# A change to a kernel

A Trainium2 kernel in raw Bass. Each change is traced through the code before it is run; then its result is given, and at the end why.

## The inputs

From the reference program:

~~~python
kernel_name = 'mk_decoder_preln_d1_seqx_r4_06ee3f'
~~~

The reference program's inputs, by name, type and shape:

~~~text
x: float32 [2, 1024, 256]
ctx_1024: float32 [2, 77, 256]
mask_BxS2_ik0: int32 [2, 77]
L0_attn_W_in: float32 [256, 4096]
L0_attn_b_in: float32 [4096]
L0_attn_W_out: float32 [1024, 256]
L0_attn_b_out: float32 [256]
L0_xattn_Wq: float32 [256, 256]
L0_xattn_bq: float32 [256]
L0_xattn_Wk: float32 [256, 256]
L0_xattn_bk: float32 [256]
L0_xattn_Wv: float32 [256, 256]
L0_xattn_bv: float32 [256]
L0_xattn_Wo: float32 [256, 256]
L0_xattn_bo: float32 [256]
L0_ffn_gate_w: float32 [8, 256]
L0_ffn_rms_w: float32 [256]
L0_ffn_W1: float32 [8, 704, 256]
L0_ffn_W2: float32 [8, 704, 256]
L0_ffn_W3: float32 [8, 256, 704]
~~~

## The kernel

This version passes the check below. Parts that the changes do not touch are left out, as marked.

~~~python
from contextlib import ExitStack
import concourse.bass as bass
from concourse import mybir
ALU = mybir.AluOpType
ACT = mybir.ActivationFunctionType
AX = mybir.AxisListType
F32 = mybir.dt.float32
F32R = mybir.dt.float32r
BF16 = mybir.dt.bfloat16
U32 = mybir.dt.uint32
P = 128
B, T, D = 2, 1024, 256
H, DH = 16, 64
DC = D // P
NT = B * T // P
SB = T // P
HALF = T // 2
G = B * H
# ... lines 19 to 26 left out
E, DE = 8, 704
NC = -(-DE // P)
DEH = DE // 2
ET = 2 * NT + E
NEG = -1e9
# ... lines 32 to 38 stand in the diff
    c[0:64, C_SEL:C_SEL + 2] = 0.25
    c[64:128, C_SEL + 34:C_SEL + 36] = 1.0
    c[0:64, C_SCALE] = -2.0
    c[64:128, C_SCALE] = 1.0
    c[[66, 67, 96, 97], C_ONE] = 1.0
    c[[65, 99], C_LO] = -1.0
    c[np.arange(P), C_HM + np.arange(P) // XD] = 1.0
    c[:, C_IOTA:C_IOTA + E] = np.arange(E)
    c[:, C_UNIT] = 1.0
    return c
def router_constants(np):
    c = np.zeros((P, R_W), np.float32)
    c[:, R_TRI:R_TRI + P] = np.triu(np.ones((P, P)), 1)
    c[:, R_ONES:R_ONES + P] = 1.0
    c[:, R_POS:R_POS + P] = np.arange(P)
    c[:, R_TILE:R_TILE + ET] = np.arange(ET)
    c[:, R_STEP:R_STEP + NT] = np.arange(NT) * P
    c[:, R_STEP] = -1.0
# ... lines 57 to 63 stand in the diff
        def sb(name, shape, dt=F32):
            return ctx.enter_context(nc.sbuf_tensor(name, shape, dt))
        def psum(name, shape, dt=F32):
            return ctx.enter_context(nc.psum_tensor(name, shape, dt))
        def sem(name):
            return ctx.enter_context(nc.semaphore(name))
        ps_s = psum("ps_s", [P, 2, T])
# ... lines 71 to 78 stand in the diff
        stats = sb("stats", [P, NT, 6])
        mean_var = sb("mean_var", [P, NT, 2])
        std = sb("std", [P, NT])
        rstd = sb("rstd", [P, NT])
# ... lines 83 to 87 left out
        qk = sb("qk", [P, T])
        qk_sq = sb("qk_sq", [P, T])
        qa = sb("qa", [P, T], F32R)
        ka = sb("ka", [P, T], F32R)
        qb = sb("qb", [96, T], F32R)
        kb = sb("kb", [96, T], F32R)
        norms = sb("norms", [P, T])
        norms_hi = sb("norms_hi", [P, T], F32R)
        vg = sb("vg", [P, 2, T])
        v_aug = sb("v_aug", [P, 2, SB, P])
        wts = sb("wts", [P, 2, SB, T])
        o_raw = sb("o_raw", [P, T])
        rinv = sb("rinv", [P, T])
        g_r = sb("g_r", [P, T])
        h_pair = sb("h_pair", [P, T])
# ... lines 103 to 105 left out
        ctx_sb = sb("ctx_sb", [P, DC, B * KC])
        b_qk_x = sb("b_qk_x", [P, 2 * DC])
        brow = sb("brow", [P, 4, D])
        mask_i = sb("mask_i", [P, B * KC], mybir.dt.int32)
        mask_f = sb("mask_f", [P, B, KC])
        k_raw = sb("k_raw", [P, B * DC, KC])
        k_blk = sb("k_blk", [P, B * DC, HPC, KC])
        v_x = sb("v_x", [KC, B, XH, XD + 1])
        gate_sb = sb("gate_sb", [P, DC, E])
# ... lines 115 to 133 left out
        gl = sb("gl", [P, NT, E])
        top = sb("top", [P, NT, 8])
        top_i = sb("top_i", [P, NT, 8], U32)
        top_f = sb("top_f", [P, NT, 2])
        pw = sb("pw", [P, 5, NT])
        w_full = sb("w_full", [P, 2, NT, E])
        eps_rms = sb("eps_rms", [P, 1])
        room = wts[:].rearrange("p a b t -> p (a b t)")
        room_at = [0]
        def take(n):
            room_at[0] += n
            return room[:, room_at[0] - n:room_at[0]]
        x_sb = take(NT * D).rearrange("p (n d) -> p n d", d=D)
# ... lines 147 to 149 left out
        w_at = room_at[0]
        W12, W3 = 2 * DC * DE, NC * D
        w12 = take(2 * W12).rearrange("p (s k c n) -> p s k c n", s=2, k=2, c=DC)
        w3_sb = take(2 * W3).rearrange("p (s n d) -> p s n d", s=2, n=NC)
        y_in = qk[:, 0:2 * D].rearrange("p (s d) -> p s d", s=2)
        y_tt = qk[:, 2 * D:4 * D].rearrange("p (s c t) -> p s c t", s=2, c=DC)
# ... lines 156 to 162 stand in the diff
        assert room_at[0] <= w_at
        room_at[0] = tile_at
        a17 = take((NT + 1) * E // 2).bitcast(BF16).rearrange("p (n e) -> p n e", e=E)
        sums = take(P).bitcast(BF16)
        over = take(E * NT).rearrange("p (e n) -> p e n", e=E)
        nt_e = take(E)
        ex_t = take(9 * E).rearrange("p (k e) -> p k e", e=E)
        starts = take(9)
        st128 = take(E)
        past = take(ET * (E - 1)).rearrange("p (i e) -> p i e", e=E - 1)
        tab_f = take(2 * ET + 10)
        base = take(NT * E).rearrange("p (n e) -> p n e", e=E)
        pick = take(NT * E).rearrange("p (n e) -> p n e", e=E)
        slot_f = take(2 * NT)
        hl_f = take(4 * NT)
        assert room_at[0] <= tile_at + H // 2 * D
# ... lines 179 to 187 stand in the diff
        tok_i = sb("tok_i", [P, ET], U32)
        tok_now = sb("tok_now", [P, 2], U32)
        names = ("x_in", "c_in", "stats_ok", "aggr_ok", "std_ok", "rstd_ok", "xn_ok", "tr_ok", "xnt_ok",
                 "w_in", "ws_ok", "xh_ok", "x2_in", "qk_proj", "vg_proj", "norm_mm", "v_turned", "s_ready", "av_done",
# ... lines 192 to 194 left out
                 "ht_in", "y_mm", "pt_mm", "xt_mm", "avx_mm", "q_mm", "ot_mm", "lg_mm", "out_mm", "yt_mm", "gl_mm",
                 "x1_ok", "st_ok", "mv_ok", "xn2_ok", "xnt2_ok", "ptd_ok", "den_ok", "o_ok", "qt_ok", "ot_ok", "l_ok",
                 "lmax_ok", "x2_ok", "st2_ok", "mv2_ok", "xin_ok", "y_ok", "yt_ok", "gl_ok", "yr_out",
                 "pta_ok", "lr1", "r1_ok", "lr2", "r2_ok", "ms_ok", "lr3", "r3_ok", "exp_ok",
# ... lines 199 to 205 stand in the diff
        xn = wts[:, 0, 0:4, :].rearrange("p a (b d) -> p (a b) d", d=D)
        block = ctx.enter_context(nc.Block())
        def rs_rows(par):
            return slice(64, 128) if par == 0 else slice(0, 64)
        def v_rows(par):
            return slice(0, 64) if par == 0 else slice(64, 128)
        @block.sync
        def _(sp):
            sp.dma_start(x_first, x.rearrange("b (n p) d -> p (b n) d", p=P)).then_inc(S_.x_in, 16)
# ... lines 215 to 226 left out
            def load_head(g, col):
                if not (isinstance(g, int) and g == 0):
                    sp.wait_ge(S_.ws_ok, 2 * g)
                src = w_in.rearrange("(c p) n -> p c n", p=P)[:, :, bass.ds(col, 4 * DH)]
                sp.dma_start(w_raw[:], src).then_inc(S_.w_in, 16)
            def store_pair(p):
                sp.wait_ge(S_.x_in, 16)
                sp.wait_ge(S_.h_ok, 2 * p + 2)
# ... lines 235 to 241 stand in the diff
                p0 = b * H // 2
                with sp.Fori(max(p0, 2), p0 + H // 2) as p:
                    for par in range(2):
# ... lines 245 to 248 left out
            sp.dma_start(x_sb, x.rearrange("b (n p) d -> p (b n) d", p=P)).then_inc(S_.x2_in, 16)
            sp.dma_start(rc, r_consts).then_inc(S_.rc_in, 16)
            sp.dma_start(w_o, w_out.rearrange("(q p) n -> p q n", p=P)).then_inc(S_.wo_in, 16)
            def load_tile(i):
                src = h_t.rearrange("(b q) p t -> b p q t", b=B)[bass.ds((i >> 3) & 1, 1), :, :, bass.ds((i & 7) * P, P)]
                sp.dma_start(h_tile, src.rearrange("b p q t -> p (b q) t")).then_inc(S_.ht_in, 16)
            def store_rows(i):
# ... lines 256 to 261 stand in the diff
                sp.dma_start(w3_sb[:, slot, 0:NC - 1], w3[bass.ds(e, 1), 0:(NC - 1) * P].rearrange(
                    "e (n p) d -> p (e n) d", p=P)).then_inc(S_.e_in, 16)
                sp.dma_start(w3_sb[0:DE - (NC - 1) * P, slot, NC - 1], w3[bass.ds(e, 1), (NC - 1) * P:DE].rearrange(
# ... lines 265 to 268 left out
            sp.wait_ge(S_.h_out, 16 * PAIRS // B)
# ... lines 270 to 276 left out
            with sp.Fori(4, NT) as i:
                store_rows(i - 4)
                sp.wait_ge(S_.x_in, 16)
# ... lines 280 to 286 left out
            with sp.Fori(1, E // 2) as e2:
                for slot in range(2):
                    used = sp.value_load(tab_i[0:1, bass.ds(2 * ET + 2 * e2 + slot - 1, 1)], min_val=1, max_val=ET)
                    sp.wait_ge(S_.x_in, 16)
# ... lines 291 to 301 stand in the diff
            for b in range(B):
                for c in range(DC):
                    for cc in range(DC):
                        pe.matmul(ps_o[:, (b * DC + c) * KC:(b * DC + c + 1) * KC], w_x_sb[:, 1, cc, c * P:(c + 1) * P],
                                  ctx_sb[:, cc, b * KC:(b + 1) * KC], start=cc == 0, stop=cc == DC - 1)
            for b in range(B):
                for cc in range(DC):
                    mm = pe.matmul(ps_o[0:KC, HALF + b * D:HALF + (b + 1) * D], ctx_sb[:, cc, b * KC:(b + 1) * KC],
# ... lines 310 to 312 left out
            for n in range(NT // 4):
                for c in range(DC):
# ... lines 315 to 317 left out
                    dst = ps_s[:, (k % 4) // 2, (k % 2) * 512:(k % 2) * 512 + 512]
# ... lines 319 to 322 left out
            def project(g, p, par, k):
                tok = ((p >> 3) & 1) * T
                for th in range(2):
                    parts = ((w_hi, xn_hi), (w_lo, xn_hi), (w_hi, xn_lo))
                    for n, (w, xn_part) in enumerate(parts):
                        for c in range(DC):
                            mm = pe.matmul(ps_p[:, th * HALF:(th + 1) * HALF], w[:, par, c, k * P:(k + 1) * P],
                                           xn_part[:, c, bass.ds(tok + th * HALF, HALF)],
                                           start=n == c == 0, stop=n == 2 and c == DC - 1)
                mm.then_inc((S_.qk_proj, S_.vg_proj)[k], 1)
            def project_qk(g, p, par, first):
                pe.wait_ge(S_.ws_ok, 2 * g + 2)
                if not first:
                    pe.wait_ge(S_.v_ok, g - 1)
                project(g, p, par, 0)
            def square_norms(g):
                pe.wait_ge(S_.qk_ok, g + 1)
                pe.wait_ge(S_.sq_ok, g + 1)
                for th in range(2):
                    mm = pe.matmul(ps_p[64:128, th * HALF:(th + 1) * HALF], cst[:, C_SEL:C_SEL + 64],
                                   qk_sq[:, th * HALF:(th + 1) * HALF], start=True, stop=True)
# ... lines 344 to 357 left out
            def distances(g, b, first):
# ... lines 359 to 525 left out
            rank = ps_s[:, 0, 0:(NT + 1) * E]
            a_flat = a17.rearrange("p n e -> p (n e)")
            pe.matmul(rank, sums[:, 0:P], a_flat, start=True, stop=True)
            for j in range(1, NT + 1):
                mm = pe.matmul(rank[:, j * E:], sums[:, P:2 * P], a_flat[:, 0:(NT + 1 - j) * E], start=False,
# ... lines 531 to 533 left out
            for r in range(2 * NT):
                mm = pe.matmul(ps_s[:, 0, 512:512 + 2 * ET], oh_lo[r // NT][:, r % NT],
                               oh_hi[r // NT][:, r % NT].rearrange("p j e -> p (j e)"), start=r == 0, stop=r == 2 * NT - 1)
            mm.then_inc(S_.tok_mm, 1)
            def turn_in(i, par, k):
                pe.wait_ge((S_.yg_even, S_.yg_odd)[par], 16 * (k + 1))
                if not (isinstance(i, int) and i == 0):
                    pe.wait_ge(S_.ytt_ok, i)
                for c in range(DC):
                    mm = pe.transpose(ps_o[:, c * P:(c + 1) * P], y_in[:, par, c * P:(c + 1) * P], ident)
                mm.then_inc(S_.yt2_mm, 1)
            def up_gate(i, par, j, slot, lead):
                if not lead:
                    pe.wait_ge(S_.hm_ok, 2 * i + j - 1)
                for k in range(2):
                    for c in range(DC):
                        mm = pe.matmul(ps_s[:, k, j * HALF:j * HALF + DEH], y_tt[:, par, c],
                                       w12[:, bass.ds(slot, 1), k, c, j * DEH:(j + 1) * DEH], start=c == 0, stop=c == DC - 1)
                mm.then_inc(S_.ug_mm, 1)
            def turn_h(i, par, lead):
                pe.wait_ge(S_.c_in, 256)
                pe.wait_ge(S_.hm_ok, 2 * i + 2)
                for n in range(NC):
                    m = min(P, DE - n * P)
                    if n == 0 and not lead:
                        pe.wait_ge(S_.hta_ok, i)
                    if n == 4 and not lead:
                        pe.wait_ge(S_.htd_ok, i)
# ... lines 562 to 565 left out
            def down(i, par, slot, lead):
                pe.wait_ge(S_.hta_ok, i + 1)
                pe.wait_ge(S_.htd_ok, i + 1)
                if not lead:
                    pe.wait_ge(S_.o_ok2, i)
                for n in range(NC):
                    m = min(P, DE - n * P)
                    mm = pe.matmul(ps_o[:, HALF:HALF + D], h_tt[0:m, par, n], w3_sb[0:m, bass.ds(slot, 1), n],
                                   start=n == 0, stop=n == NC - 1)
                mm.then_inc(S_.w3_mm, 1)
            def slot_of(i):
                return pe.value_load(tab_i[0:1, bass.ds(ET + i, 1)], min_val=0, max_val=1)
            def expert_tile(i, par, k, n, last=False):
                slot = slot_of(i)
                count = pe.value_load(tab_i[0:1, bass.ds(i, 1)], min_val=64, max_val=64 * E)
                pe.wait_ge(S_.e_in, count)
                pe.wait_ge(S_.ytt_ok, i + 1)
                up_gate(i, par, 0, slot, n == 0)
                if n >= 1:
                    turn_h(i - 1, 1 - par, n == 1)
                up_gate(i, par, 1, slot, n == 0)
                if not last:
                    turn_in(i + 1, 1 - par, k + par)
                if n >= 1:
                    down(i - 1, 1 - par, slot_of(i - 1), n == 1)
            pe.wait_ge(S_.tab_ok, 1)
            pe.wait_ge(S_.gl_ok, NT)
            pairs = pe.value_load(pairs_i[0:1, 0:1], min_val=NT - 2, max_val=ET // 2 - 2) + 2
# ... lines 594 to 599 stand in the diff
            expert_tile(2 * pairs - 2, 0, pairs - 1, 2)
            expert_tile(2 * pairs - 1, 1, pairs - 1, 2, last=True)
            turn_h(2 * pairs - 1, 1, False)
            down(2 * pairs - 1, 1, slot_of(2 * pairs - 1), False)
        @block.vector
        def _(dve):
            dve.memset(zeros, 0.0).then_inc(S_.zero_ok, 1)
# ... lines 607 to 611 left out
            dve.wait_ge(S_.x_in, 16)
# ... lines 613 to 622 left out
            for i in range(NT):
                bn = dve.tensor_scalar(xn[:, i, :], x_first[:, i, :], mean_var[:, i, 0:1], rstd[:, i:i + 1],
                                       ALU.subtract, ALU.mult)
            bn.then_inc(S_.xn_ok, 1)
            for k in range(NT // 4 * DC):
                n, c = k // DC, k % DC
                dve.wait_ge(S_.xh_ok, k + 1)
                dve.tensor_tensor(xn_lo[:, c, n * 512:(n + 1) * 512],
                                  ps_s[:, (k % 4) // 2, (k % 2) * 512:(k % 2) * 512 + 512],
                                  xn_hi[:, c, n * 512:(n + 1) * 512].bitcast(F32), ALU.subtract).then_inc(S_.xnt_ok, 1)
# ... lines 633 to 635 left out
            def copy_qk(g, p, par, first):
                dve.wait_ge(S_.qk_proj, g + 1)
                if not first:
                    dve.wait_ge(S_.hi2_ok, 2 * g)
                dve.tensor_scalar(qk[:], ps_p[:], b_qk[:, bass.ds(head_of(p, par), 1)], cst[:, C_SCALE:C_SCALE + 1],
                                  ALU.add, ALU.mult).then_inc(S_.qk_ok, 1)
            def split(g, first):
                if not first:
# ... lines 644 to 648 left out
                dve.tensor_tensor(qa[64:128], qk[0:64], qa[0:64], ALU.subtract)
                dve.tensor_tensor(kb[0:64], qk[64:128], ka[64:128], ALU.subtract)
            def copy_norms(g):
                dve.wait_ge(S_.norm_mm, g + 1)
                dve.tensor_scalar(norms[64:128], ps_p[64:128], cst[64:128, C_ONE:C_ONE + 1], None,
                                  ALU.add).then_inc(S_.norms_ok, 1)
                dve.wait_ge(S_.norms_ok, g + 1)
                dve.tensor_copy(norms_hi[64:128], norms[64:128]).then_inc(S_.norms_hi_ok, 1)
            def low_norms(g):
                dve.wait_ge(S_.norms_hi_ok, g + 1)
                dve.scalar_tensor_tensor(out=qb[64:96], in0=norms_hi[64:96].bitcast(F32), scalar=cst[64:96, C_LO:C_LO + 1],
                                         in1=norms[64:96], op0=ALU.mult, op1=ALU.add)
                dve.scalar_tensor_tensor(out=kb[64:96], in0=norms_hi[96:128].bitcast(F32), scalar=cst[96:128, C_LO:C_LO + 1],
                                         in1=norms[96:128], op0=ALU.mult, op1=ALU.add).then_inc(S_.split_ok, 1)
            def copy_vg(g, p, par, n):
# ... lines 664 to 666 left out
                dve.tensor_scalar(vg[:, par], ps_p[:], b_vg[:, bass.ds(head_of(p, par), 1)], None, ALU.add).then_inc(S_.vg_ok, 1)
# ... lines 668 to 671 left out
            def copy_values(g):
                dve.wait_ge(S_.av_done, g + 1)
                dve.tensor_copy(o_raw[:], ps_o[:]).then_inc(S_.oraw_ok, 1)
            def guard(g, par, b):
                dve.wait_ge(S_.s_ready, 8 * g + b + 1)
                dve.tensor_scalar(wts[:, par, b, :], ps_s[:, b % 2, :], 0.0, None, ALU.max).then_inc(S_.max_ok, 1)
            def gate(g, p, par, first):
                dve.wait_ge(S_.gr_ok, g + 1)
                if par == 0 and not first:
                    dve.wait_ge(S_.h_out, 16 * p)
                dve.tensor_tensor(h_pair[v_rows(par)], o_raw[v_rows(par)], g_r[64:128], ALU.mult).then_inc(S_.h_ok, 1)
# ... lines 683 to 699 left out
            def context():
                dve.tensor_scalar(mask_f[:].rearrange("p b k -> p (b k)"), mask_i[:], NEG, None, ALU.mult)
                dve.wait_ge(S_.kv_mm, 1)
                for b in range(B):
                    for c in range(DC):
                        kk = dve.tensor_scalar(k_raw[:, b * DC + c], ps_o[:, (b * DC + c) * KC:(b * DC + c + 1) * KC],
                                               b_qk_x[:, DC + c:DC + c + 1], None, ALU.add)
                kk.then_inc(S_.k_ok, 1)
                dve.wait_ge(S_.k_ok, 1)
                for bc in range(B * DC):
                    dve.tensor_tensor(k_blk[:, bc], k_raw[:, bc].unsqueeze(1).broadcast_to([P, HPC, KC]),
                                      cst[:, C_HM:C_HM + HPC].unsqueeze(2).broadcast_to([P, HPC, KC]), ALU.mult)
                for b in range(B):
                    vv = dve.tensor_tensor(v_x[:, b, :, 0:XD], ps_o[0:KC, HALF + b * D:HALF + (b + 1) * D].rearrange("p (h d) -> p h d", d=XD),
                                           brow[0:KC, 1].rearrange("p (h d) -> p h d", d=XD), ALU.add)
                vv.then_inc(S_.kv_ok, 1)
            copy_qk(0, 0, 0, True)
            split(0, True)
            copy_norms(0)
# ... lines 719 to 725 stand in the diff
            with dve.Fori(2, PAIRS - 1) as p:
                head(2 * p, p, 0, 2)
                head(2 * p + 1, p, 1, 2)
# ... lines 729 to 735 left out
            dve.tensor_tensor(x_sb, x_sb, brow[:, 0:1].broadcast_to([P, NT, D]), ALU.add).then_inc(S_.xb_ok, 1)
            copy_values(G - 1)
            bank_a, bank_b, bank_x = ps_o[:, 0:512], ps_o[:, 512:1024], ps_s[:, 1, 512:1024]
            def xt(i):
                return x_sb[:, bass.ds(i, 1), :].rearrange("p a d -> p (a d)")
            def residual(i, n):
# ... lines 742 to 746 left out
                dve.tensor_tensor(x1s[:], xt(i), bank_a[:, 0:D], ALU.add).then_inc(S_.x1_ok, 1)
# ... lines 748 to 754 left out
            def norm_x(i, n):
# ... lines 756 to 759 left out
                dve.tensor_scalar(xn2, x1s[:], mv2[:, 0, 0:1], r2[:, 0:1], ALU.subtract, ALU.mult).then_inc(S_.xn2_ok, 1)
# ... lines 761 to 763 left out
            def copy_q(i):
                dve.wait_ge(S_.q_mm, i + 1)
                for c in range(DC):
                    q = dve.tensor_scalar(q_t[:, c], bank_b[:, c * P:(c + 1) * P], b_qk_x[:, c:c + 1], XD ** -0.5, ALU.add, ALU.mult)
                q.then_inc(S_.qt_ok, 1)
            def mask_max(i, n):
# ... lines 770 to 772 left out
                m = mask_f[:, bass.ds((i >> 3) & 1, 1), :]
                for bank, h, heads in LBANKS:
                    at = (bank % 2) * HALF
                    q = dve.tensor_tensor(lg[:, h:h + heads, :],
                                          ps_s[:, bank // 2, at:at + heads * KC].rearrange("p (h k) -> p h k", k=KC),
                                          m.broadcast_to([P, heads, KC]), ALU.add)
# ... lines 779 to 783 left out
            def probs_t(i, k, n):
# ... lines 785 to 787 left out
                dve.tensor_copy(p_t[:, HPB * k:HPB * (k + 1), :].rearrange("p h t -> p (h t)"),
                                ps_p[0:KC, HALF:2 * HALF]).then_inc(S_.ptd_ok, 1)
            def divide(i):
# ... lines 791 to 794 left out
                dve.tensor_tensor(o_x, av[:, :, 0:XD], den[:].unsqueeze(2).broadcast_to([P, XH, XD]), ALU.mult).then_inc(S_.o_ok, 1)
# ... lines 796 to 798 left out
            def residual2(i, n):
                dve.wait_ge(S_.out_mm, i + 1)
                if n >= 1:
                    dve.wait_ge(S_.base_ok, i)
                dve.wait_ge(S_.x1b_ok, i + 1)
                dve.tensor_tensor(x2s[:], xt(i), bank_x[:, 0:D], ALU.add).then_inc(S_.x2_ok, 1)
# ... lines 805 to 810 left out
            def norm_x2(i, n):
                dve.wait_ge(S_.r2_ok, i + 1)
                if n >= 1:
                    dve.wait_ge(S_.base_ok, i)
                dve.tensor_scalar(xin, x2s[:], mv2[:, 1, 0:1], r2[:, 1:2], ALU.subtract, ALU.mult).then_inc(S_.xin_ok, 1)
            def expert_in(i, n):
# ... lines 817 to 819 left out
                dve.scalar_tensor_tensor(out=y_n, in0=xin, scalar=r2[:, 2:3], in1=brow[:, 3], op0=ALU.mult,
                                         op1=ALU.mult).then_inc(S_.y_ok, 1)
# ... lines 822 to 824 left out
            def copy_gates(i):
                dve.wait_ge(S_.gl_mm, i + 1)
                dve.tensor_copy(gl[:, bass.ds(i, 1), :].rearrange("p a e -> p (a e)"), bank_b[:, 0:E]).then_inc(S_.gl_ok, 1)
# ... lines 828 to 872 left out
            dve.tensor_tensor(pw[:, 0], top[:, :, 1], top[:, :, 0], ALU.subtract).then_inc(S_.dlt_ok, 1)
# ... lines 874 to 879 left out
            dve.tensor_scalar(pw[:, 2], pw[:, 1], 1.0, None, ALU.add).then_inc(S_.pw_ok, 1)
            dve.wait_ge(S_.pw_ok, 1)
            dve.reciprocal(pw[:, 3], pw[:, 2]).then_inc(S_.pw_ok, 1)
            dve.wait_ge(S_.pw_ok, 2)
            dve.tensor_tensor(pw[:, 4], pw[:, 3], pw[:, 1], ALU.mult).then_inc(S_.pw_ok, 1)
# ... lines 885 to 892 left out
            dve.tensor_copy(sums, rc[:, R_TRI:R_ONES + P])
            dve.tensor_tensor(a17[:, 0:NT], w_full[:, 0], w_full[:, 1], ALU.add).then_inc(S_.a_ok, 1)
            dve.wait_ge(S_.rc_in, 16)
            dve.wait_ge(S_.rank_mm, 1)
            dve.tensor_tensor(over, ps_s[:, 0, NT * E:(NT + 1) * E].unsqueeze(2).broadcast_to([P, E, NT]),
                              rc[:, R_STEP:R_STEP + NT].unsqueeze(1).broadcast_to([P, E, NT]), ALU.is_gt).then_inc(S_.rt_ok, 1)
            dve.wait_ge(S_.rt_ok, 1)
            dve.tensor_reduce(nt_e, over, AX.X, ALU.add).then_inc(S_.rt_ok, 1)
            dve.wait_ge(S_.rt_ok, 2)
            dve.tensor_tensor(ex_t, nt_e.unsqueeze(1).broadcast_to([P, 9, E]),
                              rc[:, R_EXCL:R_EXCL + 9 * E].rearrange("p (k e) -> p k e", e=E), ALU.mult).then_inc(S_.rt_ok, 1)
            dve.wait_ge(S_.rt_ok, 3)
            dve.tensor_reduce(starts, ex_t, AX.X, ALU.add).then_inc(S_.rt_ok, 1)
            dve.wait_ge(S_.rt_ok, 4)
            dve.tensor_scalar(st128, starts[:, 0:E], float(P), None, ALU.mult).then_inc(S_.rt_ok, 1)
            dve.tensor_tensor(past, rc[:, R_TILE:R_TILE + ET].unsqueeze(2).broadcast_to([P, ET, E - 1]),
                              starts[:, 1:E].unsqueeze(1).broadcast_to([P, ET, E - 1]), ALU.is_ge).then_inc(S_.rt_ok, 1)
            dve.wait_ge(S_.rt_ok, 5)
            dve.tensor_tensor(base, ps_s[:, 0, 0:NT * E].rearrange("p (n e) -> p n e", e=E),
                              st128.unsqueeze(1).broadcast_to([P, NT, E]), ALU.add).then_inc(S_.rt_ok, 1)
            dve.wait_ge(S_.rt_ok, 7)
            dve.tensor_reduce(tab_f[:, 0:ET], past, AX.X, ALU.add).then_inc(S_.rt_ok, 1)
            dve.tensor_tensor(pick, w_full[:, 0], base, ALU.mult).then_inc(S_.rt_ok, 1)
            dve.wait_ge(S_.rt_ok, 9)
            dve.tensor_scalar(tab_f[:, 0:ET], tab_f[:, 0:ET], 1.0, 64.0, ALU.add, ALU.mult)
            dve.tensor_tensor(past, past, rc[:, R_SIGN:R_SIGN + E - 1].unsqueeze(1).broadcast_to([P, ET, E - 1]), ALU.mult)
            dve.tensor_reduce(slot_f[:, 0:NT], pick, AX.X, ALU.add).then_inc(S_.rt_ok, 1)
            dve.wait_ge(S_.rt_ok, 10)
            dve.tensor_reduce(tab_f[:, ET:2 * ET], past, AX.X, ALU.add)
            dve.tensor_copy(tab_f[:, 2 * ET:2 * ET + 9], starts)
            dve.tensor_scalar(tab_f[:, 2 * ET + 9:], starts[:, E:E + 1], -3.0, None, ALU.add)
            dve.tensor_tensor(pick, w_full[:, 1], base, ALU.mult).then_inc(S_.rt_ok, 1)
            dve.wait_ge(S_.rt_ok, 11)
            dve.tensor_reduce(slot_f[:, NT:], pick, AX.X, ALU.add).then_inc(S_.rt_ok, 1)
            dve.tensor_copy(tab_i[:], tab_f).then_inc(S_.rt_ok, 1)
            dve.wait_ge(S_.rt_ok, 13)
            dve.tensor_scalar(pairs_i[:], tab_i[:, 2 * ET + 9:], 1, None, ALU.logical_shift_right).then_inc(S_.tab_ok, 1)
            dve.tensor_copy(slot_i[:], slot_f).then_inc(S_.slot_ok, 1)
            dve.wait_ge(S_.slot_ok, 1)
            dve.tensor_scalar(hl_i[:, 0:2 * NT], slot_i[:], P.bit_length() - 1, None, ALU.logical_shift_right)
            dve.tensor_scalar(hl_i[:, 2 * NT:], slot_i[:], P - 1, None, ALU.bitwise_and).then_inc(S_.hl_ok, 1)
            dve.wait_ge(S_.hl_ok, 1)
            dve.tensor_copy(hl_f, hl_i[:]).then_inc(S_.hl_ok, 1)
            dve.wait_ge(S_.hl_ok, 2)
            for k in range(2):
                q = dve.tensor_tensor(oh_hi[k][:, :, 0], rc[:, R_TILE:R_TILE + ET].unsqueeze(1).broadcast_to([P, NT, ET]),
                                      hl_f[:, k * NT:(k + 1) * NT].unsqueeze(2).broadcast_to([P, NT, ET]), ALU.is_equal)
            q.then_inc(S_.hl_ok, 1)
            for k in range(2):
                dve.tensor_tensor(oh_lo[k], rc[:, R_POS:R_POS + P].unsqueeze(1).broadcast_to([P, NT, P]),
                                  hl_f[:, (2 + k) * NT:(3 + k) * NT].unsqueeze(2).broadcast_to([P, NT, P]), ALU.is_equal)
            dve.wait_ge(S_.hl_ok, 3)
            for k in range(2):
                dve.tensor_tensor(oh_hi[k][:, :, 1], oh_hi[k][:, :, 0],
                                  rc[:, R_TOK:R_TOK + NT].unsqueeze(2).broadcast_to([P, NT, ET]), ALU.mult)
# ... lines 948 to 956 stand in the diff
                    dve.wait_ge(S_.ug_mm, 2 * i - 2)
                dve.tensor_copy(y_tt[:, par].rearrange("p c t -> p (c t)"), ps_o[:, 0:D]).then_inc(S_.ytt_ok, 1)
            def gated(i, par, j, n):
# ... lines 960 to 962 left out
                t = slice(j * DEH, (j + 1) * DEH)
                dve.tensor_tensor(h_sb[:, par, t], s_up[:, t], ps_s[:, 1, j * HALF:j * HALF + DEH], ALU.mult).then_inc(S_.hm_ok, 1)
            def copy_h(i, par, n):
                dve.wait_ge(S_.th_b, i + 1)
                if n >= 2:
                    dve.wait_ge(S_.w3_mm, i - 1)
                m = DE - (NC - 1) * P
                dve.tensor_copy(h_tt[:, par, 4], ps_p[:, 4 * P:5 * P])
                dve.tensor_copy(h_tt[0:m, par, 5], ps_p[0:m, 5 * P:6 * P]).then_inc(S_.htd_ok, 1)
            def expert_tile(i, par, n, last=False):
                gated(i, par, 0, n)
                if n >= 1:
                    copy_h(i - 1, 1 - par, n - 1)
# ... lines 976 to 984 stand in the diff
            pairs = dve.value_load(pairs_i[0:1, 0:1], min_val=NT - 2, max_val=ET // 2 - 2) + 2
            with dve.Fori(2, pairs - 1) as k:
                expert_tile(2 * k, 0, 3)
                expert_tile(2 * k + 1, 1, 3)
# ... lines 989 to 1009 stand in the diff
            act.wait_ge(S_.aggr_ok, 1)
            act.activation(std[:], mean_var[:, :, 1], ACT.Sqrt, bias=eps_ln[:, 0:1]).then_inc(S_.std_ok, 1)
            for k in range(NT // 4 * DC):
                n, c = k // DC, k % DC
                act.wait_ge(S_.tr_ok, k + 1)
                act.activation(xn_hi[:, c, n * 512:(n + 1) * 512], ps_s[:, (k % 4) // 2, (k % 2) * 512:(k % 2) * 512 + 512],
                               ACT.Copy).then_inc(S_.xh_ok, 1)
            def chunk(par, c):
                return wts[:, par, 2 * c:2 * c + 2, :].rearrange("p b t -> p (b t)")
            def rows(g, par, first):
                act.wait_ge(S_.oraw_ok, g + 1)
                if not first:
                    act.wait_ge(S_.gr_ok, g)
                act.activation(rinv[64:128], o_raw[rs_rows(par)], ACT.Ln, bias=eps_d[rs_rows(par), 0:1]).then_inc(S_.rln_ok, 1)
                act.wait_ge(S_.rln_ok, g + 1)
                act.activation(rinv[64:128], rinv[64:128], ACT.Exp, scale=-1.0).then_inc(S_.r_ok, 1)
            def head(g, par, n):
# ... lines 1027 to 1033 left out
                def exp(c):
                    act.wait_ge(S_.ln_ok, 4 * g + c + 1)
                    act.activation(chunk(par, c), chunk(par, c), ACT.Exp, scale=-2.0).then_inc(S_.w_ok, 1)
# ... lines 1037 to 1047 left out
            with act.Fori(1, PAIRS) as p:
# ... lines 1049 to 1051 left out
            def probs_t(i, k, n):
# ... lines 1053 to 1055 left out
                act.activation(p_t[:, HPB * k:HPB * (k + 1), :].rearrange("p h t -> p (h t)"), ps_p[0:KC, 0:HALF],
                               ACT.Copy).then_inc(S_.pta_ok, 1)
            def rstd_of(i, src, dst, scale, eps, logged, ready):
                act.activation(dst, src, ACT.Ln, bias=eps[:, 0:1], scale=scale).then_inc(logged, 1)
                act.wait_ge(logged, i + 1)
                act.activation(dst, dst, ACT.Exp, scale=-0.5).then_inc(ready, 1)
# ... lines 1062 to 1089 left out
            with act.Fori(4, NT) as t:
# ... lines 1091 to 1094 left out
            act.activation(pw[:, 1], pw[:, 0], ACT.Exp).then_inc(S_.pe_ok, 1)
            def silu(i, j, n):
# ... lines 1097 to 1099 left out
                act.activation(s_up[:, j * DEH:(j + 1) * DEH], ps_s[:, 0, j * HALF:j * HALF + DEH],
                               ACT.Silu).then_inc(S_.silu_ok, 1)
            def copy_h(i, par, n):
                act.wait_ge(S_.th_a, i + 1)
                if n >= 2:
                    act.wait_ge(S_.w3_mm, i - 1)
                act.activation(h_tt[:, par, 0:4].rearrange("p n t -> p (n t)"), ps_p[:, 0:4 * P], ACT.Copy).then_inc(S_.hta_ok, 1)
            def copy_out(i, par, k, n):
# ... lines 1108 to 1114 stand in the diff
                    copy_h(i - 1, 1 - par, n - 1)
                silu(i, 1, n)
                if n >= 1:
                    copy_out(i - 1, 1 - par, k if par else k - 1, n - 1)
# ... lines 1119 to 1123 left out
            pairs = act.value_load(pairs_i[0:1, 0:1], min_val=NT - 2, max_val=ET // 2 - 2) + 2
            with act.Fori(2, pairs) as k:
                expert_tile(2 * k, 0, k, 3)
                expert_tile(2 * k + 1, 1, k, 3)
            copy_h(2 * pairs - 1, 1, 3)
            copy_out(2 * pairs - 1, 1, pairs - 1, 3)
        @block.gpsimd
        def _(pool):
            unit = cst[:, C_UNIT:C_UNIT + 1].broadcast_to([P, T])
            def split_w(g, par, before, n):
# ... lines 1134 to 1139 left out
                pool.tensor_tensor(hi, raw, unit[:, 0:DC * 4 * DH], ALU.mult).then_inc(S_.ws_ok, 1)
                pool.wait_ge(S_.ws_ok, 2 * g + 1)
                pool.tensor_tensor(lo, raw, hi.bitcast(F32), ALU.subtract).then_inc(S_.ws_ok, 1)
            def squares(g, first, before):
                pool.wait_ge(S_.qk_ok, g + 1)
                pool.wait_ge(*before)
                if not first:
                    pool.wait_ge(S_.norm_mm, g)
                pool.tensor_tensor(qk_sq[:], qk[:], qk[:], ALU.mult).then_inc(S_.sq_ok, 1)
            def gate_rows(g, par, first, before):
                pool.wait_ge(*before)
                pool.wait_ge(S_.r_ok, g + 1)
                if not first:
                    pool.wait_ge(S_.h_ok, g)
                pool.tensor_tensor(g_r[64:128], vg[64:128, par], rinv[64:128], ALU.mult).then_inc(S_.gr_ok, 1)
            def high(g, first, before):
                pool.wait_ge(*before)
                if not first:
                    pool.wait_ge(S_.s_ready, 8 * g)
                pool.tensor_tensor(qb[0:64], qk[0:64], unit[0:64], ALU.mult).then_inc(S_.hi2_ok, 1)
                pool.wait_ge(S_.hi2_ok, 2 * g + 1)
                pool.tensor_tensor(ka[0:64], qk[64:128], unit[64:128], ALU.mult).then_inc(S_.hi2_ok, 1)
# ... lines 1162 to 1174 left out
            with pool.Fori(2, PAIRS - 1) as p:
# ... lines 1176 to 1184 left out
            def step(t, s1=True, s2=True, s4=True):
                if s4:
                    i = t - 3
                    x2 = x_sb[:, bass.ds(i, 1), :].rearrange("p a d -> p (a d)")
                    pool.wait_ge(S_.xin_ok, i + 1)
                    pool.tensor_tensor(x2, x2s[:], xin, ALU.add).then_inc(S_.base_ok, 1)
                if s2:
                    pool.wait_ge(S_.lmax_ok, t)
                    pool.tensor_tensor(lg, lg, lmax[:].unsqueeze(2).broadcast_to([P, XH, KC]), ALU.subtract).then_inc(S_.sub_ok, 1)
                if s1:
                    x1 = x_sb[:, bass.ds(t, 1), :].rearrange("p a d -> p (a d)")
                    pool.wait_ge(S_.xn2_ok, t + 1)
                    pool.tensor_tensor(x1, x1s[:], brow[:, 2], ALU.add).then_inc(S_.x1b_ok, 1)
            for t in range(4):
                step(t, s2=t >= 1, s4=t >= 3)
            with pool.Fori(4, NT) as t:
                step(t)
            for t in range(NT, NT + 3):
                step(t, s1=False, s2=t <= NT)
            def fetch(k, par, n):
# ... lines 1205 to 1211 stand in the diff
                pool.tensor_copy(tok_now[:, par:par + 1], tok_i[:, bass.ds(i, 1)]).then_inc(now, 1)
                pool.wait_ge(S_.slot_ok, 1)
# ... lines 1214 to 1242 stand in the diff
    import numpy as np
    import concourse.bacc as bacc
    from concourse.bass_utils import run_bass_kernel_spmd
    a = np.asarray
    laid_out = {
        "x": a(x),
        "ctx_t": a(ctx_1024).transpose(2, 0, 1).reshape(D, B * KC),
        "mask": a(mask_BxS2_ik0).reshape(1, B * KC),
# ... lines 1251 to 1253 left out
        "w_x": np.stack([a(w).T for w in (L0_xattn_Wq, L0_xattn_Wk, L0_xattn_Wv, L0_xattn_Wo)]),
        "b_cols": np.concatenate([a(b).reshape(DC, P).T for b in (L0_xattn_bq, L0_xattn_bk)], axis=1),
        "rows_in": np.stack([a(b) for b in (L0_attn_b_out, L0_xattn_bv, L0_xattn_bo, L0_ffn_rms_w)]),
        "gate_w": a(L0_ffn_gate_w).T,
# ... lines 1258 to 1260 left out
        "consts": constants(np),
        "r_consts": router_constants(np),
    }
    nc = bacc.Bacc("TRN2", target_bir_lowering=False, num_devices=1)
    laid_out = {n: np.ascontiguousarray(v) for n, v in laid_out.items()}
    args = [nc.dram_tensor(f"in_{n}", v.shape, mybir.dt.from_np(v.dtype), kind="ExternalInput").ap() for n, v in laid_out.items()]
    out = nc.dram_tensor("out_y", (B, T, D), F32, kind="ExternalOutput").ap()
# ... lines 1268 to 1270 left out
~~~

## The check

Each version is built for the chip and then run in the instruction-level simulator with its race detector on. The run must end, and the outputs must be finite and agree with the reference within bounds. A version can fail by a data race, a semaphore race, a deadlock, NaN or inf, wrong values, a read of memory that it has not written, or a refusal by the build. The simulator fills memory that was never written with NaN and refuses most reads of bytes that still belong to an earlier tile.

## Change 1, to the kernel above

~~~diff
--- before.py
+++ after.py
@@ -32,7 +32,8 @@
 C_ID, C_SEL, C_SCALE, C_ONE, C_LO, C_HM, C_IOTA, C_UNIT, C_W = 0, 128, 192, 193, 194, 195, 203, 211, 212
 R_TRI, R_ONES, R_POS, R_TILE, R_STEP, R_EXCL, R_SIGN, R_TOK = 0, P, 2 * P, 3 * P, 3 * P + ET, 3 * P + ET + NT, 3 * P + ET + NT + 9 * E, 3 * P + ET + NT + 10 * E
 R_LANE = R_TOK + NT
-R_W = R_LANE + 1
+R_PAD = R_LANE + 1
+R_W = R_PAD + 1
 def constants(np):
     c = np.zeros((P, C_W), np.float32)
     c[:, C_ID:C_ID + P] = np.eye(P)
@@ -57,7 +58,8 @@
     c[:, R_EXCL:R_EXCL + 9 * E] = np.tril(np.ones((9, E)), -1).reshape(-1)
     c[:, R_SIGN:R_SIGN + E - 1] = [(-1) ** k for k in range(E - 1)]
     c[:, R_TOK:R_TOK + NT] = np.arange(NT)
-    c[:, R_LANE] = np.arange(P)
+    c[:, R_LANE] = np.arange(P) + 1
+    c[:, R_PAD] = np.arange(P) + NT * P + 1
     return c
 def program(nc, x, ctx_t, mask, w_in, b_in, w_out, w_x, b_cols, rows_in, gate_w, w1, w2, w3, consts, r_consts, out):
     with ExitStack() as ctx:
@@ -71,8 +73,8 @@
         ps_o = psum("ps_o", [P, T])
         ps_p = psum("ps_p", [P, T])
         h_t = nc.dram_tensor("h_t", [PAIRS, P, T], F32, kind="Internal").ap()
-        y_rows = nc.dram_tensor("y_rows", [NT * P, D], F32, kind="Internal").ap()
-        o_rows = nc.dram_tensor("o_rows", [ET * P, D], F32, kind="Internal").ap()
+        y_rows = nc.dram_tensor("y_rows", [NT * P + P, D], F32, kind="Internal").ap()
+        acc = nc.dram_tensor("acc", [NT * P + P, D], F32, kind="Internal").ap()
         cst = sb("cst", [P, C_W])
         xn_hi = sb("xn_hi", [P, DC, B * T], F32R)
         xn_lo = sb("xn_lo", [P, DC, B * T], F32R)
@@ -156,7 +158,7 @@
         s_up = rinv[:, 0:DE]
         o_sb = norms[:, 0:2 * D].rearrange("p (s d) -> p s d", s=2)
         x_first = wts[:, 1, 0:4, :].rearrange("p a (b d) -> p (a b) d", d=D)
-        zeros = wts[:, 1, 4:4 + E * D // T, :].rearrange("p a (b d) -> p (a b) d", d=D)
+        zeros = wts[:, 1, 4, 0:D]
         room_at[0] = tile_at
         w_o = take(H // 2 * D).rearrange("p (q n) -> p q n", n=D)
         rc = take(R_W)
@@ -179,9 +181,12 @@
         flat = (v_aug[:].rearrange("p a b t -> p (a b t)"), vg[:].rearrange("p a t -> p (a t)"))
         oh_lo = [v[:, 0:NT * P // 2].bitcast(BF16).rearrange("p (n s) -> p n s", s=P) for v in flat]
         oh_hi = [v[:, 0:NT * ET].bitcast(BF16).rearrange("p (n j e) -> p n j e", j=2, e=ET) for v in (norms, qk)]
-        o_tok = room[:, w_at:w_at + 2 * NT * D].rearrange("p (k n d) -> p k n d", k=2, n=NT)
+        oh_w = [v[:, 0:3 * NT * ET // 2].bitcast(BF16).rearrange("p (j n e) -> p j n e", j=3, e=ET) for v in (o_raw, g_r)]
+        w_parts = sb("w_parts", [P, 3, 2 * NT], BF16)
+        w_rest = sb("w_rest", [P, 2, 2 * NT])
+        w_slot = sb("w_slot", [P, ET])
+        tok_put = sb("tok_put", [P, 2], U32)
         pairs_i = sb("pairs_i", [P, 1], mybir.dt.int32)
-        slot_n = sb("slot_n", [P, 2 * NT], U32)
         tab_i = sb("tab_i", [P, 2 * ET + 10], mybir.dt.int32)
         slot_i = sb("slot_i", [P, 2 * NT], U32)
         hl_i = sb("hl_i", [P, 4 * NT], U32)
@@ -199,7 +204,7 @@
                  "x1b_ok", "sub_ok", "base_ok", "top_ok", "topi_ok", "topf_ok", "dlt_ok", "pe_ok", "pw_ok", "wf_ok",
                  "rc_in", "oh_ok", "a_ok", "rank_mm", "rt_ok", "tab_ok", "slot_ok", "hl_ok", "oh2_ok", "tok_mm", "tok_ok",
                  "e_in", "now_first", "now_even", "now_odd", "yg_even", "yg_odd", "yt2_mm", "ytt_ok", "ug_mm", "silu_ok", "hm_ok", "th_a", "th_b",
-                 "hta_ok", "htd_ok", "w3_mm", "o_ok2", "os_even", "os_odd", "og0", "og1", "og2", "og3", "zero_ok", "zero_out", "slotn_ok", "acc_ok", "sum_ok", "done")
+                 "hta_ok", "htd_ok", "w3_mm", "o_ok2", "os_even", "os_odd", "put_first", "put_even", "put_odd", "zero_ok", "zero_out", "ab_out", "wp_ok", "ohw_ok", "wslot_mm", "wslot_ok", "done")
         s = {n: sem(n) for n in names}
         S_ = type("Sems", (), s)
         ident = cst[:, C_ID:C_ID + P]
@@ -235,7 +240,8 @@
                 sp.dma_start(h_t[bass.ds(p, 1)].rearrange("a p t -> p (a t)"), h_pair[:]).then_inc(S_.h_out, 16)
             load_head(0, 0)
             sp.wait_ge(S_.zero_ok, 1)
-            sp.dma_start(o_rows[2 * NT * P:].rearrange("(n p) d -> p n d", p=P), zeros).then_inc(S_.zero_out, 16)
+            sp.dma_start(y_rows[NT * P:], zeros).then_inc(S_.zero_out, 16)
+            sp.dma_start(acc[NT * P:], zeros).then_inc(S_.zero_out, 16)
             for g in range(1, 4):
                 load_head(g, g * 4 * DH)
             for b in range(B):
@@ -256,6 +262,9 @@
                 sp.wait_ge(S_.x_in, 16)
                 sp.wait_ge(S_.y_ok, i + 1)
                 sp.dma_start(y_rows[bass.ds(i * P, P)], y_n).then_inc(S_.yr_out, 16)
+                sp.wait_ge(S_.base_ok, i + 1)
+                base_rows = x_sb[:, bass.ds(i, 1), :].rearrange("p a d -> p (a d)")
+                sp.dma_start(acc[bass.ds(i * P, P)], base_rows).then_inc(S_.ab_out, 16)
             def load_expert(e, slot):
                 for k, w in enumerate((w1, w2)):
                     sp.dma_start(w12[:, slot, k], w[bass.ds(e, 1)].rearrange("e (c p) n -> p (e c) n", p=P)).then_inc(S_.e_in, 16)
@@ -291,11 +300,12 @@
                     sp.wait_ge(S_.e_in, 64 * (2 * e2 + slot))
                     sp.wait_ge(S_.w3_mm, used)
                     load_expert(2 * e2 + slot, slot)
-            for k in range(4):
-                t = slice(k * NT // 4, (k + 1) * NT // 4)
-                sp.wait_ge(S_.acc_ok, k + 1)
-                sp.dma_start(out.rearrange("b (n p) d -> p (b n) d", p=P)[:, t], x_sb[:, t]).then_inc(S_.done, 16)
-            sp.wait_ge(S_.done, 64)
+            pairs = sp.value_load(pairs_i[0:1, 0:1], min_val=NT - 2, max_val=ET // 2 - 2) + 2
+            sp.wait_ge(S_.os_even, pairs * 16)
+            sp.wait_ge(S_.os_odd, pairs * 16)
+            sp.dma_start(out.rearrange("b (e r) d -> (b e) (r d)", e=P // B),
+                         acc[0:NT * P].rearrange("(e r) d -> e (r d)", e=P)).then_inc(S_.done, 16)
+            sp.wait_ge(S_.done, 16)
         @block.tensor
         def _(pe):
             pe.wait_ge(S_.c_in, 256)
@@ -594,6 +604,12 @@
             turn_in(0, 0, 0)
             expert_tile(0, 0, 0, 0)
             expert_tile(1, 1, 0, 1)
+            for k in range(2):
+                pe.wait_ge(S_.ohw_ok, k + 1)
+                for n in range(NT):
+                    mm = pe.matmul(ps_o[:, 256:256 + 3 * ET], oh_lo[k][:, n], oh_w[k][:, :, n],
+                                   start=k == n == 0, stop=k == 1 and n == NT - 1)
+            mm.then_inc(S_.wslot_mm, 1)
             with pe.Fori(1, pairs - 1) as k:
                 expert_tile(2 * k, 0, k, 2)
                 expert_tile(2 * k + 1, 1, k, 2)
@@ -719,7 +735,7 @@
             low_norms(0)
             context()
             head(0, 0, 0, 0)
-            dve.wait_ge(S_.zero_out, 16)
+            dve.wait_ge(S_.zero_out, 32)
             head(1, 0, 1, 1)
             head(2, 1, 0, 2)
             head(3, 1, 1, 2)
@@ -948,9 +964,43 @@
                 q = dve.tensor_scalar(oh_hi[k][:, :, 0], oh_hi[k][:, :, 0], rc[:, R_LANE:R_LANE + 1], None, ALU.mult)
             q.then_inc(S_.oh2_ok, 1)
             dve.wait_ge(S_.tok_mm, 1)
-            dve.tensor_scalar(tab_f[:, 0:ET], ps_s[:, 0, 512 + ET:512 + 2 * ET], float(P), None, ALU.mult).then_inc(S_.tok_ok, 1)
+            dve.tensor_scalar(tab_f[:, 0:ET], ps_s[:, 0, 512 + ET:512 + 2 * ET], float(P), -1.0, ALU.mult, ALU.add)
+            dve.tensor_scalar(tab_f[:, ET:2 * ET], ps_s[:, 0, 512:512 + ET], 0.0, rc[:, R_PAD:R_PAD + 1],
+                              ALU.is_equal, ALU.mult).then_inc(S_.tok_ok, 1)
             dve.wait_ge(S_.tok_ok, 1)
+            dve.tensor_tensor(tab_f[:, 0:ET], tab_f[:, 0:ET], tab_f[:, ET:2 * ET], ALU.add).then_inc(S_.tok_ok, 1)
+            dve.wait_ge(S_.tok_ok, 2)
             dve.tensor_tensor(tok_i[:], tab_f[:, 0:ET], ps_s[:, 0, 512:512 + ET], ALU.add).then_inc(S_.tok_ok, 1)
+            w_all = pw[:, 3:5].rearrange("p k n -> p (k n)")
+            dve.wait_ge(S_.pw_ok, 3)
+            dve.tensor_copy(w_parts[:, 0], w_all).then_inc(S_.wp_ok, 1)
+            dve.wait_ge(S_.wp_ok, 1)
+            dve.tensor_tensor(w_rest[:, 0], w_all, w_parts[:, 0], ALU.subtract).then_inc(S_.wp_ok, 1)
+            dve.wait_ge(S_.wp_ok, 2)
+            dve.tensor_copy(w_parts[:, 1], w_rest[:, 0]).then_inc(S_.wp_ok, 1)
+            dve.wait_ge(S_.wp_ok, 3)
+            dve.tensor_tensor(w_parts[:, 2], w_rest[:, 0], w_parts[:, 1], ALU.subtract).then_inc(S_.wp_ok, 1)
+            def weigh_slots(k):
+                dve.wait_ge(S_.hl_ok, 2)
+                one_hot = oh_w[k][:, 0]
+                dve.tensor_tensor(one_hot, rc[:, R_TILE:R_TILE + ET].unsqueeze(1).broadcast_to([P, NT, ET]),
+                                  hl_f[:, k * NT:(k + 1) * NT].unsqueeze(2).broadcast_to([P, NT, ET]),
+                                  ALU.is_equal).then_inc(S_.wp_ok, 1)
+                dve.wait_ge(S_.wp_ok, 5 + 2 * k)
+                for j in (1, 2):
+                    q = dve.tensor_tensor(oh_w[k][:, j], one_hot,
+                                          w_parts[:, j, k * NT:(k + 1) * NT].unsqueeze(2).broadcast_to([P, NT, ET]), ALU.mult)
+                q.then_inc(S_.wp_ok, 1)
+                dve.wait_ge(S_.wp_ok, 6 + 2 * k)
+                dve.tensor_tensor(one_hot, one_hot, w_parts[:, 0, k * NT:(k + 1) * NT].unsqueeze(2).broadcast_to([P, NT, ET]),
+                                  ALU.mult).then_inc(S_.ohw_ok, 1)
+            def read_slot_weights():
+                part = ps_o[:, 256:256 + 3 * ET].rearrange("p (j e) -> p j e", j=3)
+                dve.wait_ge(S_.wslot_mm, 1)
+                dve.tensor_copy(w_slot[:], part[:, 0]).then_inc(S_.wslot_ok, 1)
+                for j in (1, 2):
+                    dve.wait_ge(S_.wslot_ok, j)
+                    dve.tensor_tensor(w_slot[:], w_slot[:], part[:, j], ALU.add).then_inc(S_.wslot_ok, 1)
             def copy_in(i, par, n):
                 dve.wait_ge(S_.yt2_mm, i + 1)
                 if n >= 2:
@@ -976,9 +1026,12 @@
                 gated(i, par, 1, n)
                 if not last:
                     copy_in(i + 1, 1 - par, n + 1)
+            weigh_slots(0)
             copy_in(0, 0, 0)
             expert_tile(0, 0, 0)
+            weigh_slots(1)
             expert_tile(1, 1, 1)
+            read_slot_weights()
             expert_tile(2, 0, 2)
             expert_tile(3, 1, 3)
             dve.wait_ge(S_.tab_ok, 1)
@@ -989,21 +1042,6 @@
             expert_tile(2 * pairs - 2, 0, 3)
             expert_tile(2 * pairs - 1, 1, 3, last=True)
             copy_h(2 * pairs - 1, 1, 3)
-            dve.wait_ge(S_.slot_ok, 1)
-            dve.wait_ge(S_.os_even, 16 * pairs)
-            dve.wait_ge(S_.os_odd, 16 * pairs)
-            dve.tensor_copy(slot_n[:], slot_i[:]).then_inc(S_.slotn_ok, 1)
-            dve.wait_ge(S_.base_ok, NT)
-            dve.wait_ge(S_.pw_ok, 3)
-            for c in range(4):
-                dve.wait_ge((S_.og0, S_.og1, S_.og2, S_.og3)[c], 16 * 2 * NT // 4)
-                for k in range(2):
-                    for i in range(c * NT // 4, (c + 1) * NT // 4):
-                        q = dve.scalar_tensor_tensor(out=x_sb[:, i], in0=o_tok[:, k, i], scalar=pw[:, 3 + k, i:i + 1],
-                                                     in1=x_sb[:, i], op0=ALU.mult, op1=ALU.add)
-                    q.then_inc(S_.sum_ok if k == 0 else S_.acc_ok, 1)
-                    if k == 0:
-                        dve.wait_ge(S_.sum_ok, c + 1)
         @block.scalar
         def _(act):
             act.wait_ge(S_.eps_ok, 1)
@@ -1108,7 +1146,8 @@
                 act.wait_ge(S_.w3_mm, i + 1)
                 if n >= 2:
                     act.wait_ge((S_.os_even, S_.os_odd)[par], 16 * k)
-                act.activation(o_sb[:, par], ps_o[:, HALF:HALF + D], ACT.Copy).then_inc(S_.o_ok2, 1)
+                act.wait_ge(S_.wslot_ok, 3)
+                act.activation(o_sb[:, par], ps_o[:, HALF:HALF + D], ACT.Copy, scale=w_slot[:, bass.ds(i, 1)]).then_inc(S_.o_ok2, 1)
             def expert_tile(i, par, k, n):
                 silu(i, 0, n)
                 if n >= 1:
@@ -1205,7 +1244,7 @@
                 i = 2 * k + par
                 q = (S_.yg_even, S_.yg_odd)[par]
                 now = (S_.now_even, S_.now_odd)[par] if n else S_.now_first
-                pool.wait_ge(S_.tok_ok, 2)
+                pool.wait_ge(S_.tok_ok, 3)
                 if n >= 1:
                     pool.wait_ge(q, 16 * k)
                     pool.wait_ge(S_.yt2_mm, i - 1)
@@ -1214,29 +1253,38 @@
                 pool.wait_ge(now, k if n else par + 1)
                 pool.indirect_dma_start(out=y_in[:, par], out_offset=None, in_=y_rows,
                                         in_offset=bass.IndirectOffsetOnAxis(ap=tok_now[:, par:par + 1], axis=0)).then_inc(q, 16)
-            def store(k, par):
+            def put(k, par, first=False):
                 i = 2 * k + par
-                pool.wait_ge(S_.x_in, 16)
+                now = S_.put_first if first else (S_.put_even, S_.put_odd)[par]
                 pool.wait_ge(S_.o_ok2, i + 1)
-                pool.dma_start(o_rows[bass.ds(i * P, P)], o_sb[:, par]).then_inc((S_.os_even, S_.os_odd)[par], 16)
+                if par:
+                    pool.wait_ge(S_.os_even, 16 * (k + 1))
+                if not first:
+                    pool.wait_ge(S_.os_odd, 16 * k)
+                    if not par:
+                        pool.wait_ge(S_.os_even, 16 * k)
+                pool.tensor_copy(tok_put[:, par:par + 1], tok_i[:, bass.ds(i, 1)]).then_inc(now, 1)
+                pool.wait_ge(S_.slot_ok, 1)
+                pool.wait_ge(now, par + 1 if first else k)
+                pool.indirect_dma_start(out=acc, out_offset=bass.IndirectOffsetOnAxis(ap=tok_put[:, par:par + 1], axis=0),
+                                        in_=o_sb[:, par], in_offset=None,
+                                        compute_op=ALU.add).then_inc((S_.os_even, S_.os_odd)[par], 16)
+            pool.wait_ge(S_.zero_out, 32)
             pool.wait_ge(S_.yr_out, 16 * NT)
             fetch(0, 0, 0)
             fetch(0, 1, 0)
             pool.wait_ge(S_.tab_ok, 1)
             pairs = pool.value_load(pairs_i[0:1, 0:1], min_val=NT - 2, max_val=ET // 2 - 2) + 2
-            with pool.Fori(1, pairs) as k:
+            pool.wait_ge(S_.ab_out, 16 * NT)
+            for par in range(2):
+                fetch(1, par, 1)
+                put(0, par, True)
+            with pool.Fori(2, pairs) as k:
                 for par in range(2):
                     fetch(k, par, 1)
-                    store(k - 1, par)
+                    put(k - 1, par)
             for par in range(2):
-                store(pairs - 1, par)
-            pool.wait_ge(S_.slotn_ok, 1)
-            for i in range(NT):
-                for k in range(2):
-                    r = k * NT + i
-                    pool.indirect_dma_start(out=o_tok[:, k, i], out_offset=None, in_=o_rows,
-                                            in_offset=bass.IndirectOffsetOnAxis(ap=slot_n[:, r:r + 1], axis=0)).then_inc(
-                        (S_.og0, S_.og1, S_.og2, S_.og3)[i * 4 // NT], 16)
+                put(pairs - 1, par)
 def kernel(x, ctx_1024, mask_BxS2_ik0, L0_attn_W_in, L0_attn_b_in, L0_attn_W_out, L0_attn_b_out,
            L0_xattn_Wq, L0_xattn_bq, L0_xattn_Wk, L0_xattn_bk, L0_xattn_Wv, L0_xattn_bv, L0_xattn_Wo, L0_xattn_bo,
            L0_ffn_gate_w, L0_ffn_rms_w, L0_ffn_W1, L0_ffn_W2, L0_ffn_W3):
~~~

### Trace

1. The diff, hunk by hunk.
 - Constants: `R_PAD` is added, `R_W` becomes 538, and the `R_LANE` values become p+1.
 - DRAM: `y_rows` grows by 128 rows. `acc` replaces `o_rows`.
 - SBUF: `zeros` shrinks to `wts[:, 1, 4, 0:D]`. `oh_w` is laid over `o_raw` and `g_r`. `w_parts`, `w_rest`, `w_slot`, `tok_put` are new; `o_tok`, `slot_n` go.
 - Semaphores: `put_*`, `ab_out`, `wp_ok`, `ohw_ok`, `wslot_*` replace `og*`, `slotn_ok`, `acc_ok`, `sum_ok`.
 - SP: two zero stores, a base store per tile, one DRAM-to-DRAM output.
 - PE: 32 matmuls into `ps_o[:, 256:376]`.
 - DVE: token arithmetic, `weigh_slots`, `read_slot_weights`; the final sum goes.
 - ACT: `copy_out` scales by `w_slot`.
 - Pool: `put` scatters with accumulate instead of `store`.

2. Token indices. NT=16, ET=40. For a filled slot the code gives n*128 - 1, plus 0, plus (p+1), which is n*128+p. For an empty slot both sums are 0, so -1 + (p+2049) + 0 = 2048+p. That is inside 2176 rows and distinct on each partition. Lane values reach 128, exact in bf16. `tok_ok` now reaches 3, and `fetch` waits `pool.wait_ge(S_.tok_ok, 3)`. `tab_f` has 90 columns, so `tab_f[:, ET:2 * ET]` fits; its earlier reader, the copy to `tab_i`, is behind `rt_ok` 13.

3. Does a scatter name a row twice? The Trainium skill's DMA page warns that a repeated index in one accumulate loses an addend. One tile belongs to one expert, a token's two choices are different experts, and pad rows differ by partition. No repeat occurs within a DMA.
 Between DMAs: `put(0,0)` waits on no put. `put(0,1)` waits `os_even` 16. `put(1,0)` waits `os_odd` 16 and `os_even` 16. `put(1,1)` waits `os_even` 32 and `os_odd` 16. A middle trip, `put(5,0)`, waits 80 on both. Every put follows the full count of the one before, as that page requires, and `tok_put` is protected by the same waits. `put_first` counts 1, 2; `put_even` at k=1 is 1 and the wait is `k`.

4. First contents of `acc` and `y_rows`. Pad rows come from `zeros`, two DMAs on `zero_out`; both DVE and Pool wait 32, the full count. Rows 0 to 2047 of `acc` come from `x_sb` after `base_ok`, 16 DMAs, and Pool waits `ab_out` 256 before the first put. The removed DVE sum used the same `x_sb` as its addend. The final read waits `pairs*16` on each parity, the exact number of puts. Output view: 128 rows of 16 tokens on both sides, with b*1024 + e*16 + r matching.

5. Does the `base_ok` wait in `store_rows` lock SP? `store_rows(i - 4)` at i=4 waits `base_ok` 1. Pool gives that in `step(3)`, whose `s4` part comes first, after the `s1` of `step(2)`, so tiles 0 to 2 suffice. At i=10, `base_ok` 7 needs tile 8. The wait trails the loop index by two tiles. The opening tile loads are left out, but at i=4 `store_rows(0)` requires tile 2 only.

6. Weights. `w_all` is columns (k n), 32 of them. The three bf16 parts wait on `wp_ok` 1, 2, 3. `weigh_slots(0)` makes `wp_ok` 5 and 6 and waits 5, 6; `weigh_slots(1)` makes 7 and 8 and waits 7, 8. The in-place multiply by part 0 comes after parts 1 and 2 have read `one_hot`. `oh_w` takes 960 of 1024 fp32 columns. The product contracts tokens and gives [slot lane, (j, tile)], and the three parts restore nearly fp32. The rhs `[P, 3, 40]` meets a flat 120-column output; `w12[:, bass.ds(slot, 1), ...]` is already a three-dim rhs against a two-dim output, though with a size-1 middle dim, so the build very likely compares element counts.
 `oh_lo` now lives until after tile 1, in `v_aug` and `vg`. The definitions of `h_sb` and `h_tt` are left out, so an alias there cannot be checked.

7. Deadlock over `wslot_ok`? ACT `copy_out(0)` waits `wslot_ok` 3. That needs PE past tile 1 and DVE past `copy_in(2)`. `copy_in(2)` needs `turn_in(2)`, which needs `yg_even` 32 from `fetch(1,0)`, and that is issued before `put(0,0)`. PE `down(0)` has `lead` true and does not wait `o_ok2`. DVE's `gated(1,1)` needs `silu(1,1)`, placed before `copy_out(0)` on ACT. The chain moves.
 Next, `fetch(1,1)` follows `put(0,0)`, and `put(0,1)` needs `down(1)`, which follows `turn_in(3)`, fed by `fetch(1,1)`. At k=2, `put(1,0)` needs `down(2)`, after `turn_in(4)`, fed by the earlier `fetch(2,0)`. After the loop, `put(pairs-1, par)` waits on `copy_out` and on the puts before it.

8. PSUM bank 0 of `ps_o` now has two tenants: columns 0:256 for `turn_in`, 256:376 for the weights. Both share every quadrant.
 - Is `read_slot_weights` ordered against `turn_in(3)`? `turn_in(3)` waits `yg_odd` 32, from `fetch(1,1)`, behind `put(0,0)`, behind `o_ok2` 1, behind `act.wait_ge(S_.wslot_ok, 3)`. Ordered.
 - Are the new matmuls ordered after `copy_in(2)`? PE runs `turn_in(2)`, `down(0)`, then waits only `ohw_ok` 1 and 2, both raised before DVE's `expert_tile(1, 1, 1)`. `copy_in(2)` waits `yt2_mm` 3 and `ug_mm` 2. No semaphore orders that read before the write. The bytes are disjoint, so no value is harmed in memory; the bank is the same, and the PSUM page warns that such an overlap in time is a collision.
 In time: DVE starts its 256-column copy as soon as `turn_in(2)` ends, about 0.4 µs by the 1x rate. PE first runs the six 256-column matmuls of `down(0)`. They take at least 0.64 µs at one column a cycle. DVE may still be in `gated(1,1)`, but `turn_in(2)` waits for a gather that usually comes later. An actual overlap is unlikely, yet a bank-granular order check would object.
 - `start` of the new group clears the whole bank's bits; transposes finished earlier and do not accumulate, and no other matmul falls inside the group.

9. ACT scale. `scale=w_slot[:, bass.ds(i, 1)]` is a [P,1] fp32 SBUF operand, which ACTIVATE takes. `w_slot` is complete at `wslot_ok` 3. Pad lanes get weight 0 and finite data from zero rows, so they add 0. The accumulate runs from Pool, the SWDGE side, as the DMA page demands.

10. Space. Persistent growth is 192+256+160+8-128 = 488 bytes per partition; `rc` grows by one column under an assert whose other terms are left out.

11. Weighing. Counts, indices and addends all agree. The riskiest access is the weight matmul sharing bank 0 with `copy_in(2)`: disjoint bytes, separated in practice by `down(0)` but by no semaphore. A strict bank check would make it a data race. The unseen home of `h_tt` is a lesser risk. The forecast is a pass, with the bank the main doubt.

Verdict before the run: it passes the check (chance of passing: 64 in 100).

### Result

The version failed with a data race.

~~~text
PsumBankConflict: PSUM bank conflict (core 0): DVE READ(ps_o) and the earlier PE WRITE(ps_o) both use PSUM bank 4, partitions 0-31, and nothing orders them: the earlier instruction is PE instruction #3688 and engine DVE is only synchronized with PE instructions through #3673.
Prior Instruction I-2041 :  PE Matmult out=[dt.float32@ps_o_set+256:[[1024, 128], [1, 120]]] in=[dt.bfloat16@o_raw_set+320:[[2048, 128], [640, 3], [1, 40]], dt.bfloat16@v_aug_set+1024:[[4096, 128], [1, 128]]] start_tensor_calc=False stop_tensor_calc=False tile_size=(128, 128) tile_position=(0, 0) 
Current Instruction I-3841 : DVE TensorCopy wait:S[ug_mm]>=2 out=[dt.float32@qk_set+512:[[1024, 128], [1, 256]]] in=[dt.float32@ps_o_set:[[1024, 128], [1, 256]]]  update:S[ytt_ok]++1
~~~

## Trying a fix

Step 8 found it. PE instruction 3688 writes the weights at `ps_o` +256, bank 4; DVE I-3841 is `copy_in(2)`, reading +0, synchronized only through PE #3673. PE must wait for `ytt_ok` 3, that copy's completion, before the group.

~~~diff
--- before.py
+++ after.py
@@ -605,4 +605,5 @@
             expert_tile(0, 0, 0, 0)
             expert_tile(1, 1, 0, 1)
+            pe.wait_ge(S_.ytt_ok, 3)
             for k in range(2):
                 pe.wait_ge(S_.ohw_ok, k + 1)
~~~

`copy_in(2)` raises `ytt_ok` to 3 and needs only `yt2_mm` 3 and `ug_mm` 2, which PE supplies earlier, so the wait cannot lock. The fourth increment needs `turn_in(3)`, later on PE, so the count is safe. `read_slot_weights` already precedes `turn_in(3)` through ACT and Pool. Remaining doubts are the accumulating scatters and left-out aliases; a pass is likelier. Chance of passing: 84 in 100.

The patched version passed the check.

The run confirms that ordering `copy_in(2)` before the weight matmuls is enough for the check; the patched version was not run on a chip. The patch cures the fault and gives up the overlap of those matmuls with that copy. The forecast's "needs only `yt2_mm` 3 and `ug_mm` 2" is too narrow: the copy also stands behind `gated(1,1)`, whose inputs PE and ACT supply without the weights. Moving both `weigh_slots` calls behind DVE's `expert_tile(1, 1, 1)` would also put `ohw_ok` 1 after that copy; this was not run, and left-out lines could bear on it.

## Why change 1 failed

The Trainium skill's PSUM page decides it: order accesses by bank and quadrant, not by address. It measured a TensorE write against a VectorE read, even at disjoint columns, as `PSUM_COLLISION` with wrong data read, so a chip run with overlap would be harmed. Before the change the next PE write to the bank after `copy_in(i)` was `turn_in(i + 1)`, which waits for `ytt_ok` i+1.

The trace in hindsight. Step 8 found the very pair and wrote "No semaphore orders that read before the write", then let "An actual overlap is unlikely" answer it, and step 11 forecast a pass "separated in practice by `down(0)`". Time is not an order, and the step itself said that a bank-granular check would object.

The timing was also unsound. It assumed "DVE starts its 256-column copy as soon as `turn_in(2)` ends", but `gated(i, par, 1, n)` precedes `copy_in(i + 1, 1 - par, n + 1)` on DVE, and `gated` waits on ACT's work. A later sentence admitted this, then leaned on a gather that "usually comes later". A late gather would give DVE time to finish `gated(1,1)` first, but nothing makes the gather late.

The other side holds: `turn_in(3)` is ordered after `read_slot_weights` through `wslot_ok`, `o_ok2`, `put(0,0)` and the gather of `fetch(1,1)`, and the patched version passed with that order left as it was. The byte sum of 488 and `R_W` = 538 recount correctly. The `h_tt` doubt of step 6 is not decided by any printed line, but the passing run reported no fault from it.

To carry over. When a change puts a new matmul output into a PSUM bank that another engine reads or writes in the same 32-partition quadrants, find the wait, or chain of waits, that orders the two accesses; disjoint columns and estimated durations do not replace it.
